# A change to a kernel

A Trainium2 kernel in raw Bass. Each change is traced through the code before it is run; then its result is given, and at the end why.

## The inputs

The reference program's inputs, by name, type and shape:

~~~text
x: float32 [8, 256, 128]
cond_8: float32 [8, 8]
L0_cond_W_base: float32 [128, 128]
L0_cond_b_base: float32 [128]
L0_cond_As: float32 [8, 16, 128]
L0_cond_Bs: float32 [8, 128, 16]
L0_ffn_ln1_w: float32 [128]
L0_ffn_ln1_b: float32 [128]
L0_ffn_ln2_w: float32 [128]
L0_ffn_ln2_b: float32 [128]
L0_ffn_smha_sim: float32 [128, 8]
L0_ffn_smha_gates: float32 [8]
L0_ffn_q_proj: float32 [8, 128, 128]
L0_ffn_k_proj: float32 [8, 128, 128]
L0_ffn_v_proj: float32 [8, 128, 128]
L0_ffn_o_proj: float32 [8, 128, 128]
L0_ffn_moe_sim: float32 [128, 8]
L0_ffn_moe_gates: float32 [8]
L0_ffn_w1: float32 [8, 128, 128]
L0_ffn_w2: float32 [8, 128, 128]
L1_cond_W_up: float32 [8, 256, 128]
L1_cond_b_up: float32 [8, 256]
L1_cond_W_gate: float32 [8, 256, 128]
L1_cond_b_gate: float32 [8, 256]
L1_cond_W_down: float32 [8, 128, 256]
L1_cond_b_down: float32 [8, 128]
L1_ffn_wg: float32 [128, 16]
L1_ffn_bg: float32 [16]
L1_ffn_w1: float32 [16, 128, 32]
L1_ffn_b1: float32 [16, 32]
L1_ffn_w2: float32 [16, 32, 128]
L1_ffn_b2: float32 [16, 128]
L1_ffn_gamma: float32 [128]
L1_ffn_beta: float32 [128]
L2_cond_skill_gate: float32 [8, 128, 512]
L2_cond_skill_up: float32 [8, 128, 512]
L2_cond_skill_down: float32 [8, 512, 128]
L2_cond_shared_gate: float32 [128, 512]
L2_cond_shared_up: float32 [128, 512]
L2_cond_shared_down: float32 [512, 128]
L2_ffn_phi_w: float32 [2048, 128]
L2_ffn_phi_b: float32 [2048]
L2_ffn_expert_w: float32 [64, 128, 128]
L2_ffn_expert_b: float32 [64, 128]
L3_cond_weight: float32 [8, 128, 128]
L3_cond_mask: float32 [128, 128]
L3_cond_bias: float32 [128]
L3_ffn_Wq: float32 [128, 128]
L3_ffn_Wk_c: float32 [128, 32]
L3_ffn_Wv_c: float32 [128, 32]
L3_ffn_Wk: float32 [32, 128]
L3_ffn_Wv: float32 [32, 128]
L3_ffn_Wo: float32 [128, 128]
L3_ffn_W_shared_in: float32 [128, 512]
L3_ffn_W_shared_out: float32 [256, 128]
L3_ffn_W1_shared: float32 [128, 512]
L3_ffn_W2_experts: float32 [8, 256, 128]
L3_ffn_Wg_gate: float32 [128, 2]
L3_ffn_We_gate: float32 [128, 8]
L3_ffn_group_bias: float32 [2]
L3_ffn_expert_bias: float32 [8]
L3_ffn_norm1_w: float32 [128]
L3_ffn_norm2_w: float32 [128]
~~~

## The kernel

This version passes the check below. Parts that the changes do not touch are left out, as marked.

~~~python
import numpy as np
import concourse.bass as bass
from concourse import mybir
from contextlib import ExitStack
F32 = mybir.dt.float32
BF16 = mybir.dt.bfloat16
U32 = mybir.dt.uint32
I32 = mybir.dt.int32
ALU = mybir.AluOpType
ACT = mybir.ActivationFunctionType
X = mybir.AxisListType.X
P = 128
T = 256
K = 2
NB = 8
U = 2
NI = NB // U
E = 8
EPS = 1e-5
RMS_EPS = 1e-6
NEG = -1e30
HEADS, DH = 16, 8
AVM = 64 + 8
STACK = 9 * DH
DC = 32
HALF = 1024
NSLOT = 64
PSLOT = 32
ST = 16
HEADW = 4 * P + NB + 4 + 4 * 8 + 2 * 16
SCALE0 = float(1.0 / np.sqrt(np.float32(P)))
SCALE3 = float(1.0 / np.sqrt(np.float32(DH)))
CONSTS = {}
def _constants():
    cols = []
    def put(name, a):
        a = np.asarray(a, np.float32)
        full = np.zeros((P, a.shape[1]), np.float32)
        full[:a.shape[0]] = a
        at = sum(c.shape[1] for c in cols)
        CONSTS[name] = (at, at + a.shape[1], a.shape[0])
        cols.append(full)
    k = np.arange(P)
    put("ident", np.eye(P))
    put("ones", np.ones((P, P)))
    put("causal", np.concatenate([np.where(k[None] <= k[:, None], 0, NEG), np.zeros((P, P)),
                                  np.where(k[None] <= k[:, None], 0, NEG)], 1))
    put("selR", (k[:, None] % 32 == 2 * (k[:, None] // 32) + np.arange(2 * P)[None] // P))
    put("samep", (k[:, None] % PSLOT == k[None] % PSLOT))
    pair = np.arange(0, DH, 2, dtype=np.float32) / np.float32(DH)
    inv = (np.float32(1.0) / np.float32(10000.0) ** pair).astype(np.float32)
    ang = np.arange(T, dtype=np.float32)[:, None] * inv[None]
    d = k % DH
    put("cos", np.cos(ang)[:, d // 2].T)
    put("sin", np.sin(ang)[:, d // 2].T * np.where(d % 2 == 0, -1, 1)[:, None])
    put("headg", (k[:, None] % 32 // DH == np.arange(4)[None]))
    c8 = np.arange(8 * P)[None]
    put("selM", (k[:, None] % 32 == 16 * (c8 // (4 * P)) + 4 * (c8 % (4 * P) // P) + c8 % P // 32))
    put("selD", (np.arange(64)[:, None] % 32 == np.arange(HALF)[None] // PSLOT))
    put("selP", (np.arange(64)[:, None] % PSLOT == k[None] % PSLOT))
    put("selG", ((k[:, None] % 32 < 8) & (k[:, None] % 4 == np.arange(4 * P)[None] // P)))
    put("ones3", np.ones((3, P)))
    put("later", np.tril(np.ones((3, 2)), -1))
    return np.concatenate(cols, 1)
_CONST_ARRAY = _constants()
NF32 = CONSTS["selM"][0]
NBF = CONSTS["ones3"][1] - NF32
ORDER_A = {
    "SP": """
# ... lines 70 to 79 left out
    UG0.5 SPR0.7 O1.6 UG1.5 QK.7 DN.5 NT1.6 SC.7 L1G.5 LOG1.6 VT.7 PT.7 MH0.6 AT.7 MH1.6 GTR1.6 SPR1.6 O1.7
    MOE.6 NT1.7 UG0.6 LOG1.7 MH0.7 UG1.6 MH1.7 GTR1.7 DN.6 SPR1.7 L1G.6 MOE.7 UG0.7 UG1.7 DN.7 L1G.7""",
    "ACT": """
    AF0.0 GX0.0 RX.0 GTR0.0 RW0.0 RW1.0 AF0.1 CV.0 QKC.0 EX.0 GX0.1 VC.0 PTC.0 GTR0.1 RW0.1 RW1.1 QKC.1 VC.1 AF1.0 AF0.2
    EX.1 PTC.1 GX1.0 GU0.0 GU1.0 GTR1.0 GX0.2 GTR0.2 AF1.1 SI0.0 RW0.2 RW1.2 SI1.0 GU0.1 AF0.3 GX1.1 GU1.1 DN.0
    QKC.2 GTR1.1 LX.0 GX0.3 EX.2 VC.2 PTC.2 GTR0.3 RW0.3 RW1.3 SI0.1 QKC.3 SI1.1 AF1.2 DN.1 EX.3 LX.1 AF0.4
    GX1.2 GU0.2 VC.3 PTC.3 GTR1.2 GU1.2 GX0.4 GTR0.4 AF1.3 SI0.2 RW0.4 RW1.4 SI1.2 GU0.3 DN.2 GU1.3 GX1.3 AF0.5
# ... lines 87 to 106 left out
ORDER_BD = {
# ... lines 108 to 209 left out
class Signals:
    def __init__(self, sem):
# ... lines 212 to 214 left out
        self.consts_loaded = sem("consts_loaded")
        self.spread_loaded = sem("spread_loaded")
        self.qk_loaded = sem("qk_loaded")
        self.cond_diff = sem("cond_diff")
        self.consts_bf = sem("consts_bf")
# ... lines 220 to 251 left out
        self.gate_ready = sem("gate_ready")
        self.gate_T = sem("gate_T")
        self.gateT_ready = sem("gateT_ready")
# ... lines 255 to 271 left out
        self.route_T = sem("route_T")
        self.mask_ready = sem("mask_ready")
        self.b_loaded = sem("b_loaded")
        self.phib_ready = sem("phib_ready")
        self.parts_stored = sem("parts_stored")
        self.parts_loaded = sem("parts_loaded")
        self.yr_ready = sem("yr_ready")
# ... lines 279 to 298 left out
        self.lg_mm = sem("lg_mm")
# ... lines 300 to 302 left out
        self.mdT_ready = sem("mdT_ready")
# ... lines 304 to 366 left out
def build(nc, A, out):
    with ExitStack() as ctx:
        def sb(name, shape, dt=F32):
            return ctx.enter_context(nc.sbuf_tensor(name, shape, dt))
        def per_stream(name, shape, dt=F32):
            return [sb(f"{name}{u}", shape, dt) for u in range(U)]
        PS = [ctx.enter_context(nc.psum_tensor(f"ps{u}", [P, 4, 512], F32)) for u in range(U)]
        PF = [PS[u][:, :, :].rearrange("p b c -> p (b c)") for u in range(U)]
        cst = sb("cst", [P, NF32])
        cbf = sb("cbf", [P, NBF], BF16)
        cpart = sb("cpart", [P, 2])
        condc = sb("condc", [P, NB, E])
        def con(name):
            a, b, rows = CONSTS[name]
            if a >= NF32:
                return cbf[0:rows, a - NF32:b - NF32]
            return cst[0:rows, a:b]
        ident, identb = con("ident"), sb("identb", [P, P], BF16)
        ones = con("ones")
        cos, sin = con("cos"), con("sin")
        arena_words = 35382
        arena = sb("arena", [P, arena_words])
        def region(first=0):
            at = [first]
            def take(shape, dt=F32):
                n = int(np.prod(shape[1:]))
                words = n if dt != BF16 else (n + 1) // 2
                v = arena[0:shape[0], at[0]:at[0] + words]
                at[0] += words
                assert at[0] <= arena_words, at[0]
                if dt != F32:
                    v = v.bitcast(dt)
                if len(shape) == 3:
                    v = v.rearrange("p (a b) -> p a b", a=shape[1])
                if len(shape) == 4:
                    v = v.rearrange("p (a b c) -> p a b c", a=shape[1], b=shape[2])
                return v
            return take
# ... lines 405 to 425 left out
        ta = region(NB * P + 2 * HALF + 8 * P + 4 + 2 * P + 2 + 12 * P)
# ... lines 427 to 429 left out
        def in_head(n):
            head_at[0] += n
            return head[:, head_at[0] - n:head_at[0]]
# ... lines 433 to 442 left out
        EXPW = 3 * T + 5
        wexp = [ta([P, EXPW]) for _ in range(U)]
        hsT = [yT[0][:, :, :], yT[1][:, :, :], ta([P, K, P])]
        def gate_pairs(shape):
            return [[ta(shape) for _ in range(U)] for _ in range(2)]
        nhT = [nT, [xC[u][:, :].rearrange("p (k d) -> p k d", k=K) for u in range(U)]]
        nrm, nsq = [nC, x1C], [sqC, y1C]
        gate_words = ta([P, NB * P])
        gate4 = [[gate_words[:, (2 * g + u) * T:(2 * g + u + 1) * T].rearrange("p (k c r) -> p k c r", k=K, c=4) for u in range(U)]
                 for g in range(2)]
        gateR = [ta([P, T]) for _ in range(2)]
        selR = con("selR").rearrange("k (h p) -> k h p", h=2)
        lnst, lnmv, lnva, lnrs = (gate_pairs(w) for w in ([P, K, 6], [P, K, 2], [P, K], [P, K]))
        gl_, gd, gs_, gm_ = (gate_pairs([P, K, E]) for _ in range(4))
        gss, grn, glow, gtop = (gate_pairs([P, K]) for _ in range(4))
# ... lines 458 to 462 left out
        cbf_f32 = both8m[:, 0:NBF]
# ... lines 464 to 472 left out
        tb = region()
        w3y = tb([P, NB, P])
        phiC = tb([P, 2 * HALF])
        l1w1, l1w2 = tb([P, 4, P]), tb([P, 4, P])
        l1b1 = tb([P, 4])
        l1b2 = tb([P, 2, P])
        l1g = tb([P, 2])
        shw = tb([P, 12, P])
        phib3 = tb([3, 2 * HALF], BF16)
        HID_AT = NB * P + 2 * HALF + 8 * P + 4 + 2 * P + 2 + 12 * P + HALF
        hid = [tb([P, 4, T]) for _ in range(NB)]
        skw = [tb([P, 2, 12, P]) for _ in range(U)]
# ... lines 485 to 489 left out
        phib_d = nc.dram_tensor("phib_scratch", (3, 2 * HALF), BF16).ap()
        nmd = tb([P, 16])
        nmd3 = [tb([P, P], BF16) for _ in range(2)]
        mdT = [tb([64, P], BF16) for _ in range(2)]
        dsum = tb([P, 32])
        nmc = tb([P, K, 4, 32])
        mcn = tb([P, K, 32])
# ... lines 497 to 499 left out
        rden = tb([P, K, 16])
        den_hi, den_lo, q_hi, q_lo, prod, rem = (H3[1][:, a, :].rearrange("p (k b e) -> p k b e", k=K, b=NB)
                                                 for a in range(6))
        rR, rRb = tb([P, T]), tb([P, T], BF16)
        rm8 = tb([P, 8])
        eD = [tb([P, K, HALF]) for _ in range(U)]
        td = region()
        csF = td([P, NB * P])
        td([P, 2 * HALF])
        ytl = td([P, ST, P])
# ... lines 510 to 535 left out
        EBB_AT = HID_AT + 10 * 2048 + 2048 + 2048 + 8 * P + 2 * P + 11 * ST + P
# ... lines 537 to 560 left out
        s = Signals(lambda name: ctx.enter_context(nc.semaphore(name)))
        out_stored = [s.out_stored0, s.out_stored1]
        second = [s.second0, s.second1]
        def at(b, n=1, k=0):
            return n * b + k + 1
        def loaded(b, dmas):
            return 16 * NI + 16 * dmas * (b // 2 + 1)
        def walk(order, step):
            for word in order.split():
                name, b = word.split(".")
                step(name, int(b))
        def nth(engine, steps, word):
            words = ORDER_A[engine].split()
            return sum(w.split(".")[0] in steps.split() for w in words[:words.index(word) + 1])
        w0_loads = [(w0[n], "L0_" + k) for n, k in (("q", "q_proj"), ("k", "k_proj"), ("v", "v_proj"), ("o", "o_proj"),
                                                    ("w1", "w1"), ("w2", "w2"))]
        FIRST = CONSTS["causal"][0]
        SPREAD = CONSTS["samep"][0]
        b_loads = [(l1w1, "l1w1"), (l1w2, "l1w2"), (l1b1, "l1b1"), (l1b2, "l1b2"), (l1g, "l1g"), (shw, "shared"),
                   (phiC, "phiC"), (phib, "phib"), (w3raw[:, :, :], "w3"), (mask3[:, :], "mask3")]
        c_loads = [(ebb, "expert_b")]
        d_loads = [(b3c, "bias3"), (wq, "Wq"), (wqs, "Wqs"), (wk, "Wk"),
# ... lines 583 to 587 left out
        def _(sp):
            sp.dma_start(head, A["head"]).then_inc(s.setup_loaded, 16)
            sp.dma_start(cst[:, 0:FIRST], A["consts_f"][:, 0:FIRST]).then_inc(s.setup_loaded, 16)
            for dst, src in w0_loads[:2]:
                sp.dma_start(dst, A[src]).then_inc(s.qk_loaded, 16)
            for dst in (cond, condc):
                sp.dma_start(dst[:, :, :], A["cond_bc"]).then_inc(s.spread_loaded, 16)
            sp.dma_start(cst[:, FIRST:SPREAD], A["consts_f"][:, FIRST:SPREAD]).then_inc(s.spread_loaded, 16)
            sp.dma_start(cbf_f32, A["consts_b"]).then_inc(s.consts_loaded, 16)
            sp.dma_start(cpart[:, :], A["consts_p"]).then_inc(s.consts_loaded, 16)
            for dst, src in w0_loads[2:]:
                sp.dma_start(dst, A[src]).then_inc(s.w0_loaded, 16)
            sp.dma_start(cst[:, SPREAD:], A["consts_f"][:, SPREAD:]).then_inc(s.b_loaded, 16)
            for dst, n in b_loads:
                sp.dma_start(dst, A[n]).then_inc(s.b_loaded, 16)
            sp.wait_ge(s.route_cond_ready, 1)
            def step_a(n, b):
                u = b % 2
                if n == "LE":
                    e = sp.value_load(idx[0:1, b, 0:1], min_val=0, max_val=E - 1)
                    if b >= 2:
                        sp.wait_ge(s.y1_ready, at(b - 2))
                    sp.dma_start(wexp[u], A["l1_experts"][e]).then_inc(second[u], 16)
            walk(ORDER_A["SP"], step_a)
            sp.wait_ge(s.a_done, 1)
            def step_b(n, b):
                u = b % 2
                if n == "LOAD":
                    chosen = [sp.value_load(idx[0:1, b, m:m + 1], min_val=0, max_val=E - 1) for m in range(2)]
                    if b >= 2:
                        sp.wait_ge(s.uC_mm, at(b - 2))
                    for m in range(2):
                        sp.dma_start(skw[u][:, m], A["skills"][chosen[m]]).then_inc(second[u], 16)
                if n in ("EWA", "EWB"):
                    h = ("EWA", "EWB").index(n)
                    sp.wait_ge(s.z_mm, at(4 * h + 3))
                    sp.dma_start(ew_c[h], A["expert_w"][h]).then_inc(s.ew_loaded, 16)
                if n == "EBD":
                    sp.wait_ge(s.xt_added, 4 * NB)
                    sp.wait_ge(s.mcT_ready, NB)
                    sp.wait_ge(s.selp_loaded, 16)
                    for dst, n in c_loads:
                        sp.dma_start(dst, A[n]).then_inc(s.c_loaded, 16)
                    for dst, n in d_loads:
                        sp.dma_start(dst, A[n]).then_inc(s.d_loaded, 16)
            def step_d(n, b):
                u = b % 2
                if n == "ST":
                    sp.wait_ge(s.out_ready, at(b))
                    sp.dma_start(out[b], xC[u][:, :]).then_inc(out_stored[u], 16)
            def step_bd(n, b):
                step_b(n, b)
                step_d(n, b)
            walk(ORDER_BD["SP"], step_bd)
            for u in range(2):
                sp.wait_ge(out_stored[u], 16 * NI)
            sp.sem_inc(s.stores_left, 1)
        @block.tensor
        def _(pe):
# ... lines 647 to 655 left out
            def step_a(n, b):
# ... lines 657 to 672 left out
                for g in range(2):
# ... lines 674 to 679 left out
                    if n == f"LOG{g}":
                        if b == 0:
                            pe.wait_ge(s.weff_ready, 2)
                        pe.wait_ge(s.nC_ready, nth("ACT", "AF0 AF1", f"AF{g}.{b}"))
                        for k in range(K):
                            mm(bank[:, k * 16:k * 16 + E], nrm[g][u][:, k * P:(k + 1) * P], sims[g], start=True, stop=True)
                        pe.wait_ge(s.sq_ready, nth("ACT", "AF0 AF1", f"AF{g}.{b}"))
                        for k in range(K):
                            last = mm(bank[:, k * 16 + E:k * 16 + E + 1], nsq[g][u][:, k * P:(k + 1) * P], ones[:, 0:1],
                                      start=True, stop=True)
                        last.then_inc(s.logit_mm, 1)
                    if n == f"GTR{g}":
                        pe.wait_ge(s.gate_ready, nth("DVE", "GE0 GE1", f"GE{g}.{b}"))
                        for k in range(K):
                            last = tr(bank[:, T + k * P:T + (k + 1) * P], gate4[g][u][:, k].rearrange("p c r -> p (c r)"), ident)
                        last.then_inc(s.gate_T, 1)
                    if n == f"SPR{g}":
                        pe.wait_ge(s.gateT_ready, nth("ACT", "GTR0 GTR1", f"GTR{g}.{b}"))
                        if g == 0 and b == 0:
                            pe.wait_ge(s.spread_loaded, 16 * 3)
                            pe.wait_ge(s.weff_ready, 3)
                        if g == 0 and b >= 2:
                            pe.wait_ge(s.hid_scaled, at(b - 2, 2, 1))
# ... lines 703 to 708 left out
                        last.then_inc(s.gate_bc, 1)
                if n == "QK":
                    if b == 0:
                        pe.wait_ge(s.qk_loaded, 32)
                    else:
                        pe.wait_ge(s.attn_scaled, at(b - 1, 2, 1))
                    for j, w in enumerate(("q", "k")):
# ... lines 716 to 799 left out
                    last.then_inc(s.l1_logit_mm, 1)
            walk(ORDER_A["PE"], step_a)
            pe.wait_ge(s.b_loaded, all_b)
            pe.wait_ge(s.consts_bf, 1)
            pe.wait_ge(s.a_done, 1)
            for b in range(NB):
                if b == 3:
# ... lines 807 to 814 left out
                        last = mm(PS[1][:, (2 * b + h) % 4, j * T:(j + 1) * T], l1w1[:, 2 * h + j, :], uR[:, b, :],
                                  start=True, stop=True)
                    last.then_inc(s.l1_hid_mm, 1)
            selM = con("selM").rearrange("k (a j p) -> k a j p", a=2, j=4)
            selD = con("selD")
            low, high = PS[0], PS[1]
            def step_b(n, b):
                u = b % 2
                pair = slice(32 * (b // 2), 32 * (b // 2) + 32)
                for h in range(2):
                    if n == f"BC{h}":
                        if h == 0:
                            if b == 0:
                                pe.wait_ge(s.mask_ready, 1)
                            else:
                                pe.wait_ge(s.zn_aff, at(b - 1))
                        else:
                            pe.wait_ge(s.l1_hid_ready, at(b, 2, 0))
                        for j in range(2):
                            last = mm(low[:, 1, j * T:(j + 1) * T], selM[pair, b % 2, 2 * h + j, :], rRb[pair, :], start=True, stop=True)
                        last.then_inc(s.l1_bc_mm, 1)
                if n == "Z":
                    pe.wait_ge(s.l1_hid_ready, at(b, 2, 1))
                    if b > 0:
                        pe.wait_ge(s.zn_ready, at(b - 1))
                    for k in range(K):
                        o = low[:, 0, k * P:(k + 1) * P]
                        for j in range(4):
                            mm(o, hid[b][:, j, k * P:(k + 1) * P], l1w2[:, j, :], start=j == 0, stop=False)
                        mm(o, rR[pair, k * P:(k + 1) * P], l1b2[pair, b % 2, :], start=False, stop=False)
                        last = mm(o, uR[:, b, k * P:(k + 1) * P], ident, start=False, stop=True)
                    last.then_inc(s.z_mm, 1)
                if n == "ZT":
# ... lines 848 to 886 left out
                for st_ in range(8):
                    h, k, c = st_ // 4, st_ // 2 % 2, st_ % 2
                    if n == f"LG{st_}":
                        if st_ < 2:
                            pe.wait_ge(s.uC_ready, at(b))
                            if b == 0:
                                pe.wait_ge(s.parts_loaded, 16)
                            else:
                                pe.wait_ge(s.eD_ready, at(b - 1, 8, 6 + c))
                        else:
                            pe.wait_ge(s.eD_ready, at(b, 8, st_ - 2))
                        col = h * HALF + c * 512
                        mm(high[:, c, :], uR[:, b, k * P:(k + 1) * P], phiC[:, col:col + 512], start=True, stop=False)
                        mm(high[:, c, :], con("ones3"), phib3[:, col:col + 512], start=False, stop=True).then_inc(s.lg_mm, 1)
                    if n == f"MT{st_}":
                        pe.wait_ge(s.md_ready, at(b, 8, st_))
                        if st_ > 0:
                            pe.wait_ge(s.mdT_ready, at(b, 8, st_ - 1))
                        elif b > 0:
                            pe.wait_ge(s.mcT_ready, at(b - 1))
                        tr(high[:, 3, P + 64 * c:P + 64 * (c + 1)].bitcast(BF16), nmd3[c], identb[:, :]).then_inc(s.md_T, 1)
                    if n == f"SH{st_}":
                        pe.wait_ge(s.mdT_ready, at(b, 8, st_))
                        pe.wait_ge(s.lg_read, at(b, 8, st_))
                        mm(high[:, c, :], mdT[c], selD[:, 0:512], start=False, stop=True,
# ... lines 912 to 1140 left out
            def step_bd(n, b):
                step_b(n, b)
                step_d(n, b)
            walk(ORDER_BD["PE"], step_bd)
        @block.scalar
        def _(act):
# ... lines 1147 to 1156 left out
            def step_a(n, b):
                u = b % 2
                for g in range(2):
# ... lines 1160 to 1172 left out
                    if n == f"GX{g}":
                        act.wait_ge(s.gdiff, nth("DVE", "GB0 GB1", f"GB{g}.{b}"))
                        av(gd[g][u], gd[g][u], ACT.Exp).then_inc(s.gexp, 1)
                    if n == f"GTR{g}":
                        act.wait_ge(s.gate_T, nth("PE", "GTR0 GTR1", f"GTR{g}.{b}"))
                        if b > 0:
                            act.wait_ge(s.gate_bc, nth("PE", "SPR0 SPR1", f"SPR{g}.{b - 1}"))
                        av(gateR[g], bank[:, T:2 * T], ACT.Copy).then_inc(s.gateT_ready, 1)
                for h in range(2):
                    if n == f"RW{h}":
                        act.wait_ge(s.gate_bc, nth("PE", "SPR0 SPR1", f"SPR0.{b}"))
                        if b >= 2:
                            act.wait_ge(s.attn_scaled, at(b - 2, 2, 1))
                        av(rwB[u][:, 4 * h:4 * h + 4, :].rearrange("p e t -> p (e t)"),
                           wide[:, 2 * h:2 * h + 2, :].rearrange("p c t -> p (c t)"), ACT.Copy).then_inc(s.gateB_ready, 1)
                    if n == f"GU{h}":
                        act.wait_ge(s.moe_hid, at(b, 2, h))
# ... lines 1190 to 1194 left out
                    act.wait_ge(s.cond_diff, 1)
                    av(cond[:, :, :], cond[:, :, :], ACT.Exp)
                    av(wsel[:, :, :], wsel[:, :, :], ACT.Exp).then_inc(s.sig_exp, 1)
                if n == "CV":
                    act.wait_ge(s.consts_loaded, 32)
                    av(cbf[:, :], cbf_f32, ACT.Copy)
                    av(identb[:, :], ident, ACT.Copy).then_inc(s.consts_bf, 1)
                if n == "QKC":
                    act.wait_ge(s.qk_mm, at(b))
                    if b >= 2:
                        act.wait_ge(s.score_mm, at(b - 2))
                    av(qkC[u].rearrange("p a t -> p (a t)"), mid, ACT.Copy).then_inc(s.qk_ready, 1)
                if n == "VC":
                    act.wait_ge(s.v_mm, at(b))
                    if b >= 2:
                        act.wait_ge(s.attn_mm, at(b - 2))
                    av(vT[u].rearrange("p k d -> p (k d)"), tail[:, 0:T], ACT.Copy).then_inc(s.v_ready, 1)
                if n == "EX":
                    act.wait_ge(s.mx_ready, at(b))
# ... lines 1214 to 1216 left out
                if n == "PTC":
                    act.wait_ge(s.prob_T, at(b))
                    if b >= 2:
                        act.wait_ge(s.attn_mm, at(b - 2))
                    av(attT[u], mid[:, 0:3 * P], ACT.Copy).then_inc(s.probT_ready, 1)
                for j in range(2):
                    if n == f"SI{j}":
# ... lines 1224 to 1243 left out
            def step_b(n, b):
                u = b % 2
                if n == "ZT":
                    act.wait_ge(s.zn_T, at(b))
                    if b >= 2:
                        act.wait_ge(s.x2_ready, at(b - 2))
                    av(sqC[u][:, :], low[:, 1, 0:T], ACT.Identity, scale=l1g[:, 0:1],
                       bias=l1g[:, 1:2]).then_inc(s.zn_aff, 1)
                for q in range(6):
                    if n == f"SG{q}":
                        act.wait_ge(s.sk_gate, at(b, 6, q))
                        if q == 0 and b >= 2:
                            act.wait_ge(s.uC_mm, at(b - 2))
                        av(H3[u][:, 2 * q:2 * q + 2, :].rearrange("p a t -> p (a t)"), low[:, 2, :],
                           ACT.Gelu_apprx_tanh).then_inc(s.sk_gelu, 1)
                if n == "UC":
                    act.wait_ge(s.uC_mm, at(b))
                    av(uR[:, b, :], low[:, 2, 0:T], ACT.Copy).then_inc(s.uC_ready, 1)
                if n == "UT":
                    act.wait_ge(s.uC_T, at(b))
                    if b >= 2:
                        act.wait_ge(s.xt_mm, at(b - 2, 4, 3))
                    av(uT[u].rearrange("p k d -> p (k d)"), low[:, 3, 0:T], ACT.Copy).then_inc(s.uT_ready, 1)
                for st_ in range(8):
                    h, k, c = st_ // 4, st_ // 2 % 2, st_ % 2
                    if n == f"MT{st_}":
                        act.wait_ge(s.md_T, at(b, 8, st_))
                        av(mdT[c], high[0:64, 3, P + 64 * c:P + 64 * (c + 1)].bitcast(BF16), ACT.Copy).then_inc(s.mdT_ready, 1)
                    if n == f"SH{st_}":
                        act.wait_ge(s.lg_shift, at(b, 8, st_))
                        if k == 0 and c == 0 and b > 0:
                            act.wait_ge(s.xt_mm, at(b - 1, 4, 2 * h + 1))
                        av(eD[h][:, k, c * 512:(c + 1) * 512], high[:, c, :], ACT.Exp).then_inc(s.eD_ready, 1)
                if n == "MC":
                    act.wait_ge(s.mc_T, at(b))
                    av(mcR[0:64, b, :], high[0:64, 3, 0:P].bitcast(BF16), ACT.Copy).then_inc(s.mcT_ready, 1)
                for h in range(2):
                    if n == f"JT{h}":
                        act.wait_ge(s.yn_ready, h + 1)
                        act.wait_ge(s.uC_mm, NB)
                        for t in range(8 * h, 8 * h + 8):
                            last = av(xn[:, t, :], xacc[:, t, :], ACT.Tanh, scale=rstd16[:, t:t + 1], bias=nb16[:, t:t + 1])
                        last.then_inc(s.xn_ready, 1)
                    if n == f"JN{h}":
                        act.wait_ge(s.xn_T, h + 1)
                        av(xnC[:, h * 1024:(h + 1) * 1024], PF[0][:, 1024:2048], ACT.Copy).then_inc(s.xn_copied, 1)
            low, scores = PS[0], PS[1]
            def step_d(n, b):
# ... lines 1292 to 1358 left out
            def step_bd(n, b):
                step_b(n, b)
                step_d(n, b)
            walk(ORDER_BD["ACT"], step_bd)
        @block.vector
        def _(dve):
            V = nc.vector
# ... lines 1366 to 1401 left out
            def step_a(n, b):
# ... lines 1403 to 1442 left out
                for g in range(2):
# ... lines 1444 to 1478 left out
                    if n == f"GB{g}":
# ... lines 1480 to 1491 left out
                        V.scalar_tensor_tensor(D, L, 0.0, top0.unsqueeze(2).to_broadcast(full), ALU.max,
                                               ALU.subtract).then_inc(s.gdiff, 1)
                        for k in range(K):
                            V.match_replace(S[:, k, :], m8[:, k, :], L[:, k, :], 9.0)
                        dr()
                        V.tensor_tensor(L, L, low0.unsqueeze(2).to_broadcast(full), ALU.is_gt)
                        dr()
                        V.scalar_tensor_tensor(S, S, 0.0, L, ALU.is_gt, ALU.mult)
                    if n == f"GE{g}":
                        D, S, den1 = gd[g][u], gs_[g][u], glow[g][u]
                        dr()
                        dve.wait_ge(s.gexp, nth("ACT", "GX0 GX1", f"GX{g}.{b}"))
                        if b >= 2:
                            dve.wait_ge(s.gate_T, nth("PE", "GTR0 GTR1", f"GTR{g}.{b - 2}"))
                        V.tensor_tensor(D, D, S, ALU.mult)
                        dr()
                        V.reduce_sum(den1, D, X)
                        dr()
                        V.reciprocal(den1, den1)
                        dr()
                        four = [P, K, 4, E]
                        V.tensor_tensor(gate4[g][u][:, :, :, 0:E], D.unsqueeze(2).to_broadcast(four),
                                        den1.unsqueeze(2).unsqueeze(3).to_broadcast(four), ALU.mult).then_inc(s.gate_ready, 1)
                for h in range(2):
                    half = slice(4 * h, 4 * h + 4)
                    if n == f"S8A{h}":
# ... lines 1518 to 1532 left out
                if n == "MXA":
                    dve.wait_ge(s.score_mm, at(b))
                    if b == 0:
                        dve.wait_ge(s.spread_loaded, 48)
                    if b >= 2:
                        dve.wait_ge(s.prob_T, at(b - 2))
# ... lines 1539 to 1615 left out
                dr()
            V.tensor_scalar(rR, rR, 0.0, None, ALU.is_lt)
            dr()
            V.tensor_copy(rRb, rR)
            dr().then_inc(s.mask_ready, 1)
            low, high = PS[0], PS[1]
            def step_b(n, b):
                u = b % 2
# ... lines 1624 to 1859 left out
            def step_bd(n, b):
                step_b(n, b)
                step_d(n, b)
            walk(ORDER_BD["DVE"], step_bd)
        @block.gpsimd
        def _(pool):
            G = nc.gpsimd
# ... lines 1867 to 1869 left out
            def step_a(n, b):
# ... lines 1871 to 1880 left out
                if n == "PH":
                    pool.wait_ge(s.b_loaded, all_b)
                    for j in range(3):
                        G.tensor_copy(phib_parts[:, j, :], phib)
                        pool.drain()
                        if j < 2:
                            G.tensor_tensor(phib, phib, phib_parts[:, j, :], ALU.subtract)
                            pool.drain()
                    pool.dma_start(phib_d.rearrange("j (p q) -> p j q", q=16), phib_parts[:, :, :]).then_inc(s.parts_stored, 16)
                if n == "PX":
                    pool.wait_ge(s.consts_bf, 1)
                    G.tensor_copy(selPx[0:64], con("selP").unsqueeze(1).to_broadcast([64, ST, P]))
                    pool.drain()
                    G.memset(mcR[64:67, :, :], 1.0)
                    pool.drain()
            walk(ORDER_A["POOL"], step_a)
            pool.wait_ge(s.a_done, 1)
            for c in range(2):
                G.memset(nmd3[c], 0.0)
            G.memset(mc3, 0.0)
            G.memset(xacc[:, :, :], 0.0)
            pool.drain().then_inc(s.phib_ready, 1)
            pool.wait_ge(s.parts_stored, 16)
            pool.dma_start(phib3, phib_d).then_inc(s.parts_loaded, 16)
            pool.dma_start(selPx[64:67].rearrange("k a p -> k (a p)"), phib_d).then_inc(s.selp_loaded, 16)
            def step_b(n, b):
                u = b % 2
                if n == "RSZ":
                    pool.wait_ge(s.zn_stats, 2 * NB + at(b))
                    G.tensor_scalar(varz[u], mv[u][:, :, 1], EPS, None, ALU.add)
                    pool.drain()
                    G.tensor_tensor(rstd[u][:, :], varz[u], half_neg, ALU.pow).then_inc(s.zn_rstd, 1)
                for h in range(2):
                    half = slice(8 * h, 8 * h + 8)
                    if n == f"JR{h}":
                        pool.wait_ge(s.xn_pre, h + 1)
                        G.tensor_scalar(var16[:, half], mv16[:, half, 1], EPS, None, ALU.add)
                        pool.drain()
                        G.tensor_tensor(rstd16[:, half], var16[:, half], neg16, ALU.pow).then_inc(s.yr_ready, 1)
                batches = [P, NB, P]
                if n == "W":
                    if b == 0:
                        pool.wait_ge(s.spread_loaded, 48)
                        G.tensor_tensor(w3raw[:, :, :], w3raw[:, :, :], mask3[:, :].unsqueeze(1).to_broadcast([P, E, P]), ALU.mult)
                    pool.drain()
                    y = condc[:, :, b:b + 1].to_broadcast(batches)
                    w = w3raw[:, b:b + 1, :].to_broadcast(batches)
                    G.tensor_tensor(wb3[:, :, :] if b == 0 else w3y[:, :, :], w, y, ALU.mult)
                if n == "WA" and b > 0:
                    pool.drain()
                    G.tensor_tensor(wb3[:, :, :], wb3[:, :, :], w3y[:, :, :], ALU.add)
                if n == "VZ":
                    pool.wait_ge(s.xt_added, 4 * NB)
                    G.memset(nmp, 0.0)
                    for c in range(2):
                        G.memset(V3[c], 0.0)
                    pool.drain()
                    for c in range(2):
                        G.memset(V3[c][:, :, :, DH:DH + 1], 1.0)
                    pool.drain().then_inc(s.wb3_ready, 1)
# ... lines 1941 to 1970 left out
            def step_bd(n, b):
                step_b(n, b)
                step_d(n, b)
            walk(ORDER_BD["POOL"], step_bd)
def _lay(a, *shape):
    return np.ascontiguousarray(a.reshape(*shape))
def kernel(**kw):
# ... lines 1978 to 1983 left out
    l1, l2, l3 = "L1_ffn_", "L2_cond_", "L3_ffn_"
# ... lines 1985 to 1993 left out
    shared = np.concatenate([cols4(v[l2 + "shared_gate"]), cols4(v[l2 + "shared_up"]),
                             v[l2 + "shared_down"].reshape(4, P, P).transpose(1, 0, 2)], 1)
    swap = np.arange(P) ^ 1
    ew = v["L2_ffn_expert_w"].transpose(1, 0, 2).reshape(P, 2, 32 * P).transpose(1, 0, 2)
    eb = np.repeat(v["L2_ffn_expert_b"].reshape(ST, 4, P).transpose(1, 0, 2), PSLOT, axis=0)
    phi = v["L2_ffn_phi_w"].T
    pairs = np.zeros((4, 2, 16, 2, P), np.float32)
    for a in range(2):
        pairs[:, a, :, a, :] = v[l1 + "b2"]
    pairs = pairs.reshape(P, 2, P)
    ca = _CONST_ARRAY
    A_np = {
        "x": v["x"].transpose(0, 2, 1),
# ... lines 2007 to 2016 left out
        "l1_experts": experts, "skills": skills, "shared": shared,
        "l1w1": v[l1 + "w1"].transpose(1, 0, 2).reshape(P, 4, P),
        "l1w2": v[l1 + "w2"].reshape(4, P, P).transpose(1, 0, 2),
        "l1b1": v[l1 + "b1"].reshape(4, P).T, "l1b2": pairs,
        "l1g": np.stack([v[l1 + "gamma"], v[l1 + "beta"]], 1),
        "phiC": phi, "phib": v["L2_ffn_phi_b"].reshape(P, 16),
        "expert_w": ew, "expert_b": eb,
# ... lines 2024 to 2036 left out
    A = {n: nc.dram_tensor("in_" + n, a.shape, F32, kind="ExternalInput").ap() for n, a in A_np.items()}
    out = nc.dram_tensor("out", (NB, P, T), F32, kind="ExternalOutput").ap()
# ... lines 2039 to 2042 left out
~~~

## The check

Each version is built for the chip and then run in the instruction-level simulator with its race detector on. The run must end, and the outputs must be finite and agree with the reference within bounds. A version can fail by a data race, a semaphore race, a deadlock, NaN or inf, wrong values, a read of memory that it has not written, or a refusal by the build. The simulator fills memory that was never written with NaN and refuses most reads of bytes that still belong to an earlier tile.

## Change 1, to the kernel above

~~~diff
--- before.py
+++ after.py
@@ -45,7 +45,6 @@
     put("ones", np.ones((P, P)))
     put("causal", np.concatenate([np.where(k[None] <= k[:, None], 0, NEG), np.zeros((P, P)),
                                   np.where(k[None] <= k[:, None], 0, NEG)], 1))
-    put("selR", (k[:, None] % 32 == 2 * (k[:, None] // 32) + np.arange(2 * P)[None] // P))
     put("samep", (k[:, None] % PSLOT == k[None] % PSLOT))
     pair = np.arange(0, DH, 2, dtype=np.float32) / np.float32(DH)
     inv = (np.float32(1.0) / np.float32(10000.0) ** pair).astype(np.float32)
@@ -54,8 +53,10 @@
     put("cos", np.cos(ang)[:, d // 2].T)
     put("sin", np.sin(ang)[:, d // 2].T * np.where(d % 2 == 0, -1, 1)[:, None])
     put("headg", (k[:, None] % 32 // DH == np.arange(4)[None]))
-    c8 = np.arange(8 * P)[None]
-    put("selM", (k[:, None] % 32 == 16 * (c8 // (4 * P)) + 4 * (c8 % (4 * P) // P) + c8 % P // 32))
+    put("rowb", (k[:, None] // 16 == np.arange(NB)[None]))
+    c4 = np.arange(4 * P)[None]
+    put("selR", (k[:, None] % 32 < 3 * E) & (k[:, None] % E == 2 * (k[:, None] // 32) + np.arange(2 * P)[None] // P))
+    put("selM", (k[:, None] % 16 == 4 * (c4 // P) + c4 % P // 32))
     put("selD", (np.arange(64)[:, None] % 32 == np.arange(HALF)[None] // PSLOT))
     put("selP", (np.arange(64)[:, None] % PSLOT == k[None] % PSLOT))
     put("selG", ((k[:, None] % 32 < 8) & (k[:, None] % 4 == np.arange(4 * P)[None] // P)))
@@ -63,7 +64,7 @@
     put("later", np.tril(np.ones((3, 2)), -1))
     return np.concatenate(cols, 1)
 _CONST_ARRAY = _constants()
-NF32 = CONSTS["selM"][0]
+NF32 = CONSTS["selR"][0]
 NBF = CONSTS["ones3"][1] - NF32
 ORDER_A = {
     "SP": """
@@ -80,7 +81,7 @@
     UG0.5 SPR0.7 O1.6 UG1.5 QK.7 DN.5 NT1.6 SC.7 L1G.5 LOG1.6 VT.7 PT.7 MH0.6 AT.7 MH1.6 GTR1.6 SPR1.6 O1.7
     MOE.6 NT1.7 UG0.6 LOG1.7 MH0.7 UG1.6 MH1.7 GTR1.7 DN.6 SPR1.7 L1G.6 MOE.7 UG0.7 UG1.7 DN.7 L1G.7""",
     "ACT": """
-    AF0.0 GX0.0 RX.0 GTR0.0 RW0.0 RW1.0 AF0.1 CV.0 QKC.0 EX.0 GX0.1 VC.0 PTC.0 GTR0.1 RW0.1 RW1.1 QKC.1 VC.1 AF1.0 AF0.2
+    AF0.0 GX0.0 CVA.0 RX.0 GTR0.0 RW0.0 RW1.0 AF0.1 QKC.0 CV.0 EX.0 GX0.1 VC.0 PTC.0 GTR0.1 RW0.1 RW1.1 QKC.1 VC.1 AF1.0 AF0.2
     EX.1 PTC.1 GX1.0 GU0.0 GU1.0 GTR1.0 GX0.2 GTR0.2 AF1.1 SI0.0 RW0.2 RW1.2 SI1.0 GU0.1 AF0.3 GX1.1 GU1.1 DN.0
     QKC.2 GTR1.1 LX.0 GX0.3 EX.2 VC.2 PTC.2 GTR0.3 RW0.3 RW1.3 SI0.1 QKC.3 SI1.1 AF1.2 DN.1 EX.3 LX.1 AF0.4
     GX1.2 GU0.2 VC.3 PTC.3 GTR1.2 GU1.2 GX0.4 GTR0.4 AF1.3 SI0.2 RW0.4 RW1.4 SI1.2 GU0.3 DN.2 GU1.3 GX1.3 AF0.5
@@ -272,6 +273,7 @@
         self.route_T = sem("route_T")
         self.mask_ready = sem("mask_ready")
         self.b_loaded = sem("b_loaded")
+        self.l1b2_loaded = sem("l1b2_loaded")
         self.phib_ready = sem("phib_ready")
         self.parts_stored = sem("parts_stored")
         self.parts_loaded = sem("parts_loaded")
@@ -381,10 +383,13 @@
             if a >= NF32:
                 return cbf[0:rows, a - NF32:b - NF32]
             return cst[0:rows, a:b]
+        def con_all_rows(name):
+            a, b, _ = CONSTS[name]
+            return cbf[:, a - NF32:b - NF32]
         ident, identb = con("ident"), sb("identb", [P, P], BF16)
         ones = con("ones")
         cos, sin = con("cos"), con("sin")
-        arena_words = 35382
+        arena_words = 35396
         arena = sb("arena", [P, arena_words])
         def region(first=0):
             at = [first]
@@ -447,10 +452,10 @@
             return [[ta(shape) for _ in range(U)] for _ in range(2)]
         nhT = [nT, [xC[u][:, :].rearrange("p (k d) -> p k d", k=K) for u in range(U)]]
         nrm, nsq = [nC, x1C], [sqC, y1C]
-        gate_words = ta([P, NB * P])
-        gate4 = [[gate_words[:, (2 * g + u) * T:(2 * g + u + 1) * T].rearrange("p (k c r) -> p k c r", k=K, c=4) for u in range(U)]
+        gate_words = ta([P, 4 * P])
+        gate4 = [[gate_words[:, (2 * g + u) * P:(2 * g + u + 1) * P].bitcast(BF16).rearrange("p (k c r) -> p k c r", k=K, c=4) for u in range(U)]
                  for g in range(2)]
-        gateR = [ta([P, T]) for _ in range(2)]
+        gateR = [ta([P, T], BF16) for _ in range(2)]
         selR = con("selR").rearrange("k (h p) -> k h p", h=2)
         lnst, lnmv, lnva, lnrs = (gate_pairs(w) for w in ([P, K, 6], [P, K, 2], [P, K], [P, K]))
         gl_, gd, gs_, gm_ = (gate_pairs([P, K, E]) for _ in range(4))
@@ -475,10 +480,10 @@
         phiC = tb([P, 2 * HALF])
         l1w1, l1w2 = tb([P, 4, P]), tb([P, 4, P])
         l1b1 = tb([P, 4])
-        l1b2 = tb([P, 2, P])
+        tb([P, 2 * P])
         l1g = tb([P, 2])
         shw = tb([P, 12, P])
-        phib3 = tb([3, 2 * HALF], BF16)
+        phib3 = tb([P, 2 * HALF], BF16)
         HID_AT = NB * P + 2 * HALF + 8 * P + 4 + 2 * P + 2 + 12 * P + HALF
         hid = [tb([P, 4, T]) for _ in range(NB)]
         skw = [tb([P, 2, 12, P]) for _ in range(U)]
@@ -490,7 +495,7 @@
         phib_d = nc.dram_tensor("phib_scratch", (3, 2 * HALF), BF16).ap()
         nmd = tb([P, 16])
         nmd3 = [tb([P, P], BF16) for _ in range(2)]
-        mdT = [tb([64, P], BF16) for _ in range(2)]
+        mdT = [tb([P, P], BF16) for _ in range(2)]
         dsum = tb([P, 32])
         nmc = tb([P, K, 4, 32])
         mcn = tb([P, K, 32])
@@ -500,9 +505,10 @@
         rden = tb([P, K, 16])
         den_hi, den_lo, q_hi, q_lo, prod, rem = (H3[1][:, a, :].rearrange("p (k b e) -> p k b e", k=K, b=NB)
                                                  for a in range(6))
-        rR, rRb = tb([P, T]), tb([P, T], BF16)
+        rR, rRb = tb([P, T]), tb([P, NB, T], BF16)
         rm8 = tb([P, 8])
         eD = [tb([P, K, HALF]) for _ in range(U)]
+        l1b2 = tb([P, NB, P])
         td = region()
         csF = td([P, NB * P])
         td([P, 2 * HALF])
@@ -576,7 +582,7 @@
                                                     ("w1", "w1"), ("w2", "w2"))]
         FIRST = CONSTS["causal"][0]
         SPREAD = CONSTS["samep"][0]
-        b_loads = [(l1w1, "l1w1"), (l1w2, "l1w2"), (l1b1, "l1b1"), (l1b2, "l1b2"), (l1g, "l1g"), (shw, "shared"),
+        b_loads = [(l1w1, "l1w1"), (l1w2, "l1w2"), (l1b1, "l1b1"), (l1g, "l1g"), (shw, "shared"),
                    (phiC, "phiC"), (phib, "phib"), (w3raw[:, :, :], "w3"), (mask3[:, :], "mask3")]
         c_loads = [(ebb, "expert_b")]
         d_loads = [(b3c, "bias3"), (wq, "Wq"), (wqs, "Wqs"), (wk, "Wk"),
@@ -588,12 +594,13 @@
         def _(sp):
             sp.dma_start(head, A["head"]).then_inc(s.setup_loaded, 16)
             sp.dma_start(cst[:, 0:FIRST], A["consts_f"][:, 0:FIRST]).then_inc(s.setup_loaded, 16)
+            sp.dma_start(cbf_f32[:, 0:2 * P], A["consts_b"][:, 0:2 * P]).then_inc(s.qk_loaded, 16)
             for dst, src in w0_loads[:2]:
                 sp.dma_start(dst, A[src]).then_inc(s.qk_loaded, 16)
             for dst in (cond, condc):
                 sp.dma_start(dst[:, :, :], A["cond_bc"]).then_inc(s.spread_loaded, 16)
             sp.dma_start(cst[:, FIRST:SPREAD], A["consts_f"][:, FIRST:SPREAD]).then_inc(s.spread_loaded, 16)
-            sp.dma_start(cbf_f32, A["consts_b"]).then_inc(s.consts_loaded, 16)
+            sp.dma_start(cbf_f32[:, 2 * P:], A["consts_b"][:, 2 * P:]).then_inc(s.consts_loaded, 16)
             sp.dma_start(cpart[:, :], A["consts_p"]).then_inc(s.consts_loaded, 16)
             for dst, src in w0_loads[2:]:
                 sp.dma_start(dst, A[src]).then_inc(s.w0_loaded, 16)
@@ -610,6 +617,7 @@
                     sp.dma_start(wexp[u], A["l1_experts"][e]).then_inc(second[u], 16)
             walk(ORDER_A["SP"], step_a)
             sp.wait_ge(s.a_done, 1)
+            sp.dma_start(l1b2, A["l1b2"]).then_inc(s.l1b2_loaded, 16)
             def step_b(n, b):
                 u = b % 2
                 if n == "LOAD":
@@ -690,13 +698,16 @@
                         last.then_inc(s.logit_mm, 1)
                     if n == f"GTR{g}":
                         pe.wait_ge(s.gate_ready, nth("DVE", "GE0 GE1", f"GE{g}.{b}"))
+                        if g == 0 and b == 0:
+                            pe.wait_ge(s.consts_bf, 1)
                         for k in range(K):
-                            last = tr(bank[:, T + k * P:T + (k + 1) * P], gate4[g][u][:, k].rearrange("p c r -> p (c r)"), ident)
+                            last = tr(bank[:, T:T + P].bitcast(BF16)[:, k * P:(k + 1) * P],
+                                      gate4[g][u][:, k].rearrange("p c r -> p (c r)"), identb[:, :])
                         last.then_inc(s.gate_T, 1)
                     if n == f"SPR{g}":
                         pe.wait_ge(s.gateT_ready, nth("ACT", "GTR0 GTR1", f"GTR{g}.{b}"))
                         if g == 0 and b == 0:
-                            pe.wait_ge(s.spread_loaded, 16 * 3)
+                            pe.wait_ge(s.consts_bf, 1)
                             pe.wait_ge(s.weff_ready, 3)
                         if g == 0 and b >= 2:
                             pe.wait_ge(s.hid_scaled, at(b - 2, 2, 1))
@@ -709,7 +720,7 @@
                         last.then_inc(s.gate_bc, 1)
                 if n == "QK":
                     if b == 0:
-                        pe.wait_ge(s.qk_loaded, 32)
+                        pe.wait_ge(s.qk_loaded, 48)
                     else:
                         pe.wait_ge(s.attn_scaled, at(b - 1, 2, 1))
                     for j, w in enumerate(("q", "k")):
@@ -800,7 +811,7 @@
                     last.then_inc(s.l1_logit_mm, 1)
             walk(ORDER_A["PE"], step_a)
             pe.wait_ge(s.b_loaded, all_b)
-            pe.wait_ge(s.consts_bf, 1)
+            pe.wait_ge(s.consts_bf, 2)
             pe.wait_ge(s.a_done, 1)
             for b in range(NB):
                 if b == 3:
@@ -815,33 +826,34 @@
                         last = mm(PS[1][:, (2 * b + h) % 4, j * T:(j + 1) * T], l1w1[:, 2 * h + j, :], uR[:, b, :],
                                   start=True, stop=True)
                     last.then_inc(s.l1_hid_mm, 1)
-            selM = con("selM").rearrange("k (a j p) -> k a j p", a=2, j=4)
-            selD = con("selD")
+            selM = con("selM").rearrange("k (j p) -> k j p", j=4)
+            selD = con_all_rows("selD")
+            ones_rows = con_all_rows("ones3")
             low, high = PS[0], PS[1]
             def step_b(n, b):
                 u = b % 2
-                pair = slice(32 * (b // 2), 32 * (b // 2) + 32)
                 for h in range(2):
                     if n == f"BC{h}":
                         if h == 0:
-                            if b == 0:
-                                pe.wait_ge(s.mask_ready, 1)
-                            else:
+                            pe.wait_ge(s.mask_ready, at(b))
+                            if b > 0:
                                 pe.wait_ge(s.zn_aff, at(b - 1))
                         else:
                             pe.wait_ge(s.l1_hid_ready, at(b, 2, 0))
                         for j in range(2):
-                            last = mm(low[:, 1, j * T:(j + 1) * T], selM[pair, b % 2, 2 * h + j, :], rRb[pair, :], start=True, stop=True)
+                            last = mm(low[:, 1, j * T:(j + 1) * T], selM[:, 2 * h + j, :], rRb[:, b, :], start=True, stop=True)
                         last.then_inc(s.l1_bc_mm, 1)
                 if n == "Z":
                     pe.wait_ge(s.l1_hid_ready, at(b, 2, 1))
                     if b > 0:
                         pe.wait_ge(s.zn_ready, at(b - 1))
+                    else:
+                        pe.wait_ge(s.l1b2_loaded, 16)
                     for k in range(K):
                         o = low[:, 0, k * P:(k + 1) * P]
                         for j in range(4):
                             mm(o, hid[b][:, j, k * P:(k + 1) * P], l1w2[:, j, :], start=j == 0, stop=False)
-                        mm(o, rR[pair, k * P:(k + 1) * P], l1b2[pair, b % 2, :], start=False, stop=False)
+                        mm(o, rR[:, k * P:(k + 1) * P], l1b2[:, b, :], start=False, stop=False)
                         last = mm(o, uR[:, b, k * P:(k + 1) * P], ident, start=False, stop=True)
                     last.then_inc(s.z_mm, 1)
                 if n == "ZT":
@@ -897,7 +909,7 @@
                             pe.wait_ge(s.eD_ready, at(b, 8, st_ - 2))
                         col = h * HALF + c * 512
                         mm(high[:, c, :], uR[:, b, k * P:(k + 1) * P], phiC[:, col:col + 512], start=True, stop=False)
-                        mm(high[:, c, :], con("ones3"), phib3[:, col:col + 512], start=False, stop=True).then_inc(s.lg_mm, 1)
+                        mm(high[:, c, :], ones_rows, phib3[:, col:col + 512], start=False, stop=True).then_inc(s.lg_mm, 1)
                     if n == f"MT{st_}":
                         pe.wait_ge(s.md_ready, at(b, 8, st_))
                         if st_ > 0:
@@ -1177,7 +1189,7 @@
                         act.wait_ge(s.gate_T, nth("PE", "GTR0 GTR1", f"GTR{g}.{b}"))
                         if b > 0:
                             act.wait_ge(s.gate_bc, nth("PE", "SPR0 SPR1", f"SPR{g}.{b - 1}"))
-                        av(gateR[g], bank[:, T:2 * T], ACT.Copy).then_inc(s.gateT_ready, 1)
+                        av(gateR[g], bank[:, T:T + P].bitcast(BF16), ACT.Copy).then_inc(s.gateT_ready, 1)
                 for h in range(2):
                     if n == f"RW{h}":
                         act.wait_ge(s.gate_bc, nth("PE", "SPR0 SPR1", f"SPR0.{b}"))
@@ -1195,10 +1207,13 @@
                     act.wait_ge(s.cond_diff, 1)
                     av(cond[:, :, :], cond[:, :, :], ACT.Exp)
                     av(wsel[:, :, :], wsel[:, :, :], ACT.Exp).then_inc(s.sig_exp, 1)
+                if n == "CVA":
+                    av(identb[:, :], ident, ACT.Copy)
+                    act.wait_ge(s.qk_loaded, 48)
+                    av(cbf[:, 0:2 * P], cbf_f32[:, 0:2 * P], ACT.Copy).then_inc(s.consts_bf, 1)
                 if n == "CV":
                     act.wait_ge(s.consts_loaded, 32)
-                    av(cbf[:, :], cbf_f32, ACT.Copy)
-                    av(identb[:, :], ident, ACT.Copy).then_inc(s.consts_bf, 1)
+                    av(cbf[:, 2 * P:], cbf_f32[:, 2 * P:], ACT.Copy).then_inc(s.consts_bf, 1)
                 if n == "QKC":
                     act.wait_ge(s.qk_mm, at(b))
                     if b >= 2:
@@ -1268,7 +1283,7 @@
                     h, k, c = st_ // 4, st_ // 2 % 2, st_ % 2
                     if n == f"MT{st_}":
                         act.wait_ge(s.md_T, at(b, 8, st_))
-                        av(mdT[c], high[0:64, 3, P + 64 * c:P + 64 * (c + 1)].bitcast(BF16), ACT.Copy).then_inc(s.mdT_ready, 1)
+                        av(mdT[c], high[:, 3, P + 64 * c:P + 64 * (c + 1)].bitcast(BF16), ACT.Copy).then_inc(s.mdT_ready, 1)
                     if n == f"SH{st_}":
                         act.wait_ge(s.lg_shift, at(b, 8, st_))
                         if k == 0 and c == 0 and b > 0:
@@ -1498,7 +1513,7 @@
                         dr()
                         V.scalar_tensor_tensor(S, S, 0.0, L, ALU.is_gt, ALU.mult)
                     if n == f"GE{g}":
-                        D, S, den1 = gd[g][u], gs_[g][u], glow[g][u]
+                        D, S, den1, parts = gd[g][u], gs_[g][u], glow[g][u], gate4[g][u]
                         dr()
                         dve.wait_ge(s.gexp, nth("ACT", "GX0 GX1", f"GX{g}.{b}"))
                         if b >= 2:
@@ -1510,8 +1525,16 @@
                         V.reciprocal(den1, den1)
                         dr()
                         four = [P, K, 4, E]
-                        V.tensor_tensor(gate4[g][u][:, :, :, 0:E], D.unsqueeze(2).to_broadcast(four),
-                                        den1.unsqueeze(2).unsqueeze(3).to_broadcast(four), ALU.mult).then_inc(s.gate_ready, 1)
+                        V.tensor_tensor(D, D, den1.unsqueeze(2).to_broadcast([P, K, E]), ALU.mult)
+                        dr()
+                        V.tensor_copy(parts[:, :, :, 0:E], D.unsqueeze(2).to_broadcast(four))
+                        dr()
+                        V.tensor_tensor(D, D, parts[:, :, 0, 0:E], ALU.subtract)
+                        dr()
+                        V.tensor_copy(parts[:, :, :, E:2 * E], D.unsqueeze(2).to_broadcast(four))
+                        dr()
+                        V.tensor_tensor(parts[:, :, :, 2 * E:3 * E], D.unsqueeze(2).to_broadcast(four),
+                                        parts[:, :, :, E:2 * E], ALU.subtract).then_inc(s.gate_ready, 1)
                 for h in range(2):
                     half = slice(4 * h, 4 * h + 4)
                     if n == f"S8A{h}":
@@ -1616,8 +1639,9 @@
                 dr()
             V.tensor_scalar(rR, rR, 0.0, None, ALU.is_lt)
             dr()
-            V.tensor_copy(rRb, rR)
-            dr().then_inc(s.mask_ready, 1)
+            for b in range(NB):
+                V.tensor_scalar(rRb[:, b, :], rR, con("rowb")[:, b:b + 1], None, ALU.mult).then_inc(s.mask_ready, 1)
+            dr()
             low, high = PS[0], PS[1]
             def step_b(n, b):
                 u = b % 2
@@ -1888,20 +1912,21 @@
                             pool.drain()
                     pool.dma_start(phib_d.rearrange("j (p q) -> p j q", q=16), phib_parts[:, :, :]).then_inc(s.parts_stored, 16)
                 if n == "PX":
-                    pool.wait_ge(s.consts_bf, 1)
+                    pool.wait_ge(s.consts_bf, 2)
                     G.tensor_copy(selPx[0:64], con("selP").unsqueeze(1).to_broadcast([64, ST, P]))
                     pool.drain()
                     G.memset(mcR[64:67, :, :], 1.0)
                     pool.drain()
             walk(ORDER_A["POOL"], step_a)
             pool.wait_ge(s.a_done, 1)
+            G.memset(phib3, 0.0)
             for c in range(2):
                 G.memset(nmd3[c], 0.0)
             G.memset(mc3, 0.0)
             G.memset(xacc[:, :, :], 0.0)
             pool.drain().then_inc(s.phib_ready, 1)
             pool.wait_ge(s.parts_stored, 16)
-            pool.dma_start(phib3, phib_d).then_inc(s.parts_loaded, 16)
+            pool.dma_start(phib3[0:3, :], phib_d).then_inc(s.parts_loaded, 16)
             pool.dma_start(selPx[64:67].rearrange("k a p -> k (a p)"), phib_d).then_inc(s.selp_loaded, 16)
             def step_b(n, b):
                 u = b % 2
@@ -1997,10 +2022,10 @@
     ew = v["L2_ffn_expert_w"].transpose(1, 0, 2).reshape(P, 2, 32 * P).transpose(1, 0, 2)
     eb = np.repeat(v["L2_ffn_expert_b"].reshape(ST, 4, P).transpose(1, 0, 2), PSLOT, axis=0)
     phi = v["L2_ffn_phi_w"].T
-    pairs = np.zeros((4, 2, 16, 2, P), np.float32)
-    for a in range(2):
-        pairs[:, a, :, a, :] = v[l1 + "b2"]
-    pairs = pairs.reshape(P, 2, P)
+    own_rows = np.zeros((NB, 16, NB, P), np.float32)
+    for b in range(NB):
+        own_rows[b, :, b, :] = v[l1 + "b2"]
+    own_rows = own_rows.reshape(P, NB, P)
     ca = _CONST_ARRAY
     A_np = {
         "x": v["x"].transpose(0, 2, 1),
@@ -2017,7 +2042,7 @@
         "l1_experts": experts, "skills": skills, "shared": shared,
         "l1w1": v[l1 + "w1"].transpose(1, 0, 2).reshape(P, 4, P),
         "l1w2": v[l1 + "w2"].reshape(4, P, P).transpose(1, 0, 2),
-        "l1b1": v[l1 + "b1"].reshape(4, P).T, "l1b2": pairs,
+        "l1b1": v[l1 + "b1"].reshape(4, P).T, "l1b2": own_rows,
         "l1g": np.stack([v[l1 + "gamma"], v[l1 + "beta"]], 1),
         "phiC": phi, "phib": v["L2_ffn_phi_b"].reshape(P, 16),
         "expert_w": ew, "expert_b": eb,
~~~

### Trace

1. Hunks in order.
- Constants: `selR` moves behind `headg` with a three-part pattern, `selM` shrinks to 4·P columns, `rowb` is new. `NF32` now begins at `selR`.
- ACT order: `CVA.0` is added after `GX0.0`; `CV.0` moves behind `QKC.0`.
- Semaphore `l1b2_loaded`; helper `con_all_rows`; `arena_words` 35396.
- `gate_words` [P,512], `gate4` as a BF16 view, `gateR` BF16.
- `l1b2` moves to the end of `tb` as [P,NB,P]; `phib3` and `mdT` get 128 rows; `rRb` is [P,NB,T].
- SP: `l1b2` leaves `b_loads`, the `consts_b` load is split, `l1b2` is loaded after `a_done`.
- PE: GTR, SPR, QK, BC, Z, LG and SH change.
- ACT: GTR, CVA, CV, MT. DVE: GE and mask. Pool: PX wait, `memset(phib3)`, DMA into three rows. Host: `own_rows`.

2. Constant indices. The order after `headg` is rowb (8), selR (256), selM (512), selD (1024), selP (128), selG (512), ones3 (128). NBF = 256+512+1024+128+512+128 = 2560, where it was 2816, so `both8m[:, 0:NBF]` narrows. `cbf[:, 0:2 * P]` is exactly selR. FIRST is still causal and SPREAD still samep. `put` pads every constant to 128 rows with zeros, so `con_all_rows("selD")` and `con_all_rows("ones3")` read zeros below rows 64 and 3. The host slices for `consts_f` and `consts_b` are left out.

3. Does the split conversion order staging and use? `cbf_f32[:, 0:2 * P]` raises `qk_loaded`, now three DMAs or 48; CVA and QK both wait 48, the full total. The rest and `cpart` raise `consts_loaded` to 32, and CV waits 32. `consts_bf` is raised by CVA to 1 and CV to 2, both on ACT, whose queue is strict FIFO according to the Trainium skill on PSUM. SPR and GTR wait 1; the PE of phase B and Pool's PX wait 2. `ident` needs only `setup_loaded`, whose ACT wait is unseen. ACT reaches CVA after GX0.0, which waits `gdiff`; that value comes from the logits, made by PE with `ones` from the same load.

4. Is there a cycle? GTR0.0 on PE waits CVA.0; CVA waits only for DMAs and follows GX0.0, which needs `gdiff` from GB0.0. GE0.0 needs GX0.0. RX.0 follows CVA and waits `cond_diff`. CV.0 behind QKC.0 waits only DMAs, while QKC.0 waits `qk_mm`. No arrow returns from GTR0.0 to CVA.0.

5. `both8m` is staging until CV.0, and CV.0 now completes later. Its phase-A writers are left out. CV.0 still precedes EX.0 and PTC.0 in ACT's order, so anything that depends on attention follows it; a writer ordered only by QKC.0 would lose its order. Nothing printed shows such a writer, which leaves a residual doubt.

6. Gate bytes. `gate_words` per (g,u) is 128 words = 256 BF16 = 2·4·32. GE fills r = 0..7, 8..15, 16..23 of each block of 32; columns 24..31 depend on an initial fill that is left out. The old code wrote only 0..7 of 32 and transposed all of them, so a fill of `gate_words` had to exist; all-zero words are BF16 zeros too.

GE arithmetic: normalised D; p0 = bf16(D); D −= p0; p1 = bf16(D); p2 = D − p1. A `dr()` stands between each dependent pair, the last op raises `gate_ready`, and for b ≥ 2 the `gate_T` wait precedes the first write of `parts`. Operand shapes stay [P,K,4,E]; both inputs are SBUF at partition 0.

7. Transposes. Output `bank[:, T:T + P].bitcast(BF16)[:, k * P:...]` gives BF16 columns 0..127 and 128..255, that is fp32 words T..T+63 and T+64..T+127. Input, identity and output are all BF16. The Trainium skill on PSUM says a 2-byte transpose writes aligned pairs when the step is one and runs are even; 128 is even and starts on a word boundary. ACT reads the 256 BF16 from PSUM, legal at any element-aligned dtype, and writes `gateR` in SBUF. The same skill says such a transpose clears the bank's bits; the LOG groups there are each `start=True, stop=True`, so no open LOG sum is affected.

8. SPR. Row k = 32c+r, r < 24, r%8 == 2c+h: the three parts of expert 2c+h add up against ones. For c=3, h=1 that is r = 7, 15, 23. Products with ones are exact and accumulate in FP32. The matmul lines are left out, but both operands changed to BF16 together. The removed `spread_loaded` wait protected selR, which now comes under `consts_bf`; causal has its own wait in MXA and condc in Pool's W.

9. Mask. `rowb` lies in `cst[:, SPREAD:]`, counted by `b_loaded`. Is DVE ordered after it? The lines that build rR are left out; PE waits `b_loaded` all_b before the phase-B matmuls, and `route_T` appears to follow there, but the chain is not visible in full. `rRb[:, b, :]` = rR·rowb, each instruction raising `mask_ready`; BC0.b waits b+1: 1, 4 at b=3, 8 at b=7. rR itself is complete before the first, by `dr()`. Selection: k%16 == 4j + c//32 matches eight rows, only rows 16b..16b+15 being nonzero. The old a-offset 16·(b%2) inside the pair chose the same row.

10. Z: `rR[:, ...]` with `l1b2[:, b, :]`; `own_rows[b, :, b, :]` is nonzero only in rows 16b..16b+15, so the other batches contribute zero. `l1b2_loaded` 16 is waited for at b=0, and PE order covers the rest. The `all_b` definition is left out, so its following of `len(b_loads)` is unseen; removing an entry would hang only a fixed count.

11. Space. tb grows by 896 (rRb) + 1024 = 1920 words; ta shrinks by 512+256. Some tb lines are left out, so the total cannot be formed. SBUF outside the arena falls: cst by 248 words, cbf by 256 BF16; the arena grows 14 words. The old 2·P slot is kept by `tb([P, 2 * P])`, so HID_AT holds.

12. Overlays. `l1b2` is written after `a_done`. `ebb` begins at 6918+20480+4096+1024+256+176+128 = 33078 and may cover it, but EBD waits `xt_added` 4·NB, behind Z.7 through uC and LG. The EWA write waits `z_mm` 4 and is aimed elsewhere by constants that did not move.

13. phib3. After `a_done` Pool zeroes 128 rows, drains, then DMAs rows 0..2 and raises `parts_loaded`; LG at b=0 waits 16. Rows 3..127 are zero against zero rows of ones3, so no NaN enters. mdT: the transpose already writes 128 rows, nmd3 is zeroed, and ACT copies all 128 before SH reads them.

14. Weighing. No certain fault appears on the printed lines. The riskiest new access is BF16 `gateR` and selR in SPR0.0, closed by `gateT_ready` and `pe.wait_ge(s.consts_bf, 1)` behind `qk_loaded` 48. The remaining doubts are a hidden reuse of moved bytes and the hidden ordering of rowb, which would be data races. The forecast is a pass.

Verdict before the run: it passes the check (chance of passing: 77 in 100).

### Result

The version passed the check.

## Why change 1 passed

A near version failed with a semaphore race:

~~~text
SemaphoreRace: Activation (I-5659) waits for semaphore $103 consts_loaded >= 16, which can be met by SP (I-54) (incremented it to 16) and also by SP (I-61) (incremented it to 48): on hardware the wait may pass after either.
~~~

From that version to this one:

~~~diff
--- before.py
+++ after.py
@@ -595,5 +595,5 @@
             sp.dma_start(head, A["head"]).then_inc(s.setup_loaded, 16)
             sp.dma_start(cst[:, 0:FIRST], A["consts_f"][:, 0:FIRST]).then_inc(s.setup_loaded, 16)
-            sp.dma_start(cbf_f32[:, 0:2 * P], A["consts_b"][:, 0:2 * P]).then_inc(s.consts_loaded, 16)
+            sp.dma_start(cbf_f32[:, 0:2 * P], A["consts_b"][:, 0:2 * P]).then_inc(s.qk_loaded, 16)
             for dst, src in w0_loads[:2]:
                 sp.dma_start(dst, A[src]).then_inc(s.qk_loaded, 16)
@@ -699,4 +699,6 @@
                     if n == f"GTR{g}":
                         pe.wait_ge(s.gate_ready, nth("DVE", "GE0 GE1", f"GE{g}.{b}"))
+                        if g == 0 and b == 0:
+                            pe.wait_ge(s.consts_bf, 1)
                         for k in range(K):
                             last = tr(bank[:, T:T + P].bitcast(BF16)[:, k * P:(k + 1) * P],
@@ -706,5 +708,5 @@
                         pe.wait_ge(s.gateT_ready, nth("ACT", "GTR0 GTR1", f"GTR{g}.{b}"))
                         if g == 0 and b == 0:
-                            pe.wait_ge(s.consts_bf, 16 // 16)
+                            pe.wait_ge(s.consts_bf, 1)
                             pe.wait_ge(s.weff_ready, 3)
                         if g == 0 and b >= 2:
@@ -719,5 +721,5 @@
                 if n == "QK":
                     if b == 0:
-                        pe.wait_ge(s.qk_loaded, 32)
+                        pe.wait_ge(s.qk_loaded, 48)
                     else:
                         pe.wait_ge(s.attn_scaled, at(b - 1, 2, 1))
@@ -1208,8 +1210,8 @@
                 if n == "CVA":
                     av(identb[:, :], ident, ACT.Copy)
-                    act.wait_ge(s.consts_loaded, 16)
+                    act.wait_ge(s.qk_loaded, 48)
                     av(cbf[:, 0:2 * P], cbf_f32[:, 0:2 * P], ACT.Copy).then_inc(s.consts_bf, 1)
                 if n == "CV":
-                    act.wait_ge(s.consts_loaded, 48)
+                    act.wait_ge(s.consts_loaded, 32)
                     av(cbf[:, 2 * P:], cbf_f32[:, 2 * P:], ACT.Copy).then_inc(s.consts_bf, 1)
                 if n == "QKC":
@@ -1911,5 +1913,5 @@
                     pool.dma_start(phib_d.rearrange("j (p q) -> p j q", q=16), phib_parts[:, :, :]).then_inc(s.parts_stored, 16)
                 if n == "PX":
-                    pool.wait_ge(s.consts_bf, 1)
+                    pool.wait_ge(s.consts_bf, 2)
                     G.tensor_copy(selPx[0:64], con("selP").unsqueeze(1).to_broadcast([64, ST, P]))
                     pool.drain()
~~~

The easiest place to break was the split load of `consts_b`, because `CVA` needs its first part early. In this version `sp.dma_start(cbf_f32[:, 0:2 * P], ...)` joins the two weight loads on `qk_loaded`. That makes three DMAs of 16, and both `act.wait_ge(s.qk_loaded, 48)` and QK's `pe.wait_ge(s.qk_loaded, 48)` ask for the full 48. The other two loads alone raise `consts_loaded`, and `CV` waits for their full 32.

The near version put both parts of `consts_b` and the `cpart` load on `consts_loaded`, and `CVA` waited for 16. The message names that wait, met by I-54 (to 16) and also by I-61 (to 48). I-54 is likely the selR part and I-61 the `cpart` load.

The deciding rule is on the Trainium skill's DMA page: engines finish independently, and with two DMAs in flight on one semaphore a wait for a partial sum can pass before the earlier DMA has landed. The message reports the same ambiguity. On a chip `CVA` could then have converted staging that had not arrived (not run). QK's 32 became 48 too, since a third DMA now shares its semaphore.

The trace in hindsight. The forecast was right. Step 3 decided it: it counted `qk_loaded` as "three DMAs or 48" and found every wait on it at the full total, with `consts_loaded` at 32.

One remark in step 6 is too wide: "Operand shapes stay [P,K,4,E]" holds for the three operations that write `parts`, while the new multiply and subtraction that write `D` work on [P, K, E].

Step 5 (writers of `both8m`), step 9 (DVE behind the load of `rowb`), step 10 (`all_b`) and step 12 (where `ew_c` lies) rested on left-out lines. So did the initial fill of `gate_words` in step 6 and the reading of `RX` in step 4. The clean run settles these doubts for the check: no race, hang or NaN came from them. It does not show which hidden line closes each one.

To carry over. When a load is split so that one part can be used early, count the DMAs on each semaphore and check that every wait on it, including waits that were there before another DMA joined, asks for the full total of those in flight together; an increment ordered after the wait, or after the increments that the wait counts, may be left out.
